# Weighted graph aggregation with residual, then a routed mixture-of-experts feed-forward layer

A Trainium2 kernel in raw Bass, and a series of changes to it. Each change is traced through the code, then its result is given.

The kernel normalises node rows, gathers them per edge group, scales them by edge weight and sums them into `agg_t` through one-hot matmuls, with GpSimd gathering, ACT and DVE splitting rows into high and low parts, and PE summing in four PSUM banks. From round `FUSE` on, each round of seven groups also carries one pair of node tiles through projection, residual, second normalisation and transposition, using `agg_pair`, `z_pair`, `ps_project` and `ps_turn` at index 0. Two late pairs follow the loop, the first at index 1 and the last, a single tile, at index 0. An `Else` branch handles edge lists that are not regular, after which come routing and the expert layers, the latter over `zt_h` and `zt_l`. Every engine has its own instruction list, and counting semaphores such as `z_made`, `z_turned`, `z_high` and `z_low` order them.

## The inputs

The reference program's inputs, by name, type and shape:

~~~text
x: float32 [3125, 256]
src: int32 [50000]
dst: int32 [50000]
edge_weight: float32 [50000]
L0_gnn_weight: float32 [256, 256]
L0_ffn_Wr: float32 [256, 8]
L0_ffn_br: float32 [8]
L0_ffn_W1: float32 [8, 256, 512]
L0_ffn_b1: float32 [8, 512]
L0_ffn_W2: float32 [8, 512, 256]
L0_ffn_b2: float32 [8, 256]
L0_ffn_gamma: float32 [256]
L0_ffn_beta: float32 [256]
~~~

## The kernel

This version passes the check below. Parts that the changes do not touch are left out, as marked.

~~~python
import math
from contextlib import ExitStack
import concourse.bass as bass
from concourse import mybir
ALU = mybir.AluOpType
ACT = mybir.ActivationFunctionType
AX = mybir.AxisListType
F32 = mybir.dt.float32
F32R = mybir.dt.float32r
I32 = mybir.dt.int32
U32 = mybir.dt.uint32
P = 128
EPS = 1e-5
CHUNKS = 4
GROUP = CHUNKS * P
WIN = 40
SLOTS = 7
SUM_BANKS = 4
SUM_GAP = 3
LAG = 3
POOL_TILES = 2
FUSE = 3
FUSE_SLOT = 2
SPAN_TILES = 3
HALVES = 2
TILE_AFTER = (2, 5, 7)
SUM_AFTER = (3, 6, 7)
CAPACITY_FACTOR = 1.25
PREP_SRC, PREP_REL, PREP_FLAG, PREP_ALL = 1, 5, 13, 17
ROUTE_COLS, ROUTE_MAX0, ROUTE_MAX1, ROUTE_TOP, ROUTE_PAIR, ROUTE_DENSE, ROUTE_BIAS = 1, 4, 12, 16, 17, 23, 26
ROOT_MAGIC = float(0x5F3759DF)
NEWTON = 3
NEWTON_STEPS = 3 + 4 * NEWTON
def gnn_moe(nc, x, src, dst, edge_weight, gnn_w, wr, br, w1, b1, w2, b2, gamma, beta, table, out):
# ... lines 35 to 37 left out
    KD = dim // P
    FB = hidden // P
    HB = 2 * FB
# ... lines 41 to 43 left out
    even = full // 16 * 16
    rounds = groups // SLOTS
    assert groups == rounds * SLOTS and groups == full + 1 and groups <= P
    tiles = -(-nodes // P)
    tail = nodes - (tiles - 1) * P
# ... lines 49 to 52 left out
    pairs = tiles // 2
    early = rounds - FUSE
    late = [(k, min(2, tiles - 2 * k), (k - early + 1) % 2) for k in range(early, pairs + 1)]
    assert len(late) == 2 and tiles == 2 * pairs + 1
    first_checked = SLOTS * FUSE + FUSE_SLOT - LAG
    assert first_checked + SLOTS * early == groups - 1
    SPAN = SPAN_TILES * P
    spans = tiles // SPAN_TILES
    assert tiles == spans * SPAN_TILES + 1 and spans % 2 == 0
    tiles_up = (spans + 1) * SPAN_TILES
    LAST = ((1, 0, SPAN_TILES), (0, SPAN_TILES, SPAN_TILES + 1))
    capacity = float(math.ceil(nodes * CAPACITY_FACTOR / experts))
    with ExitStack() as ctx:
        def sb(name, shape, dt=F32):
            return ctx.enter_context(nc.sbuf_tensor(name, shape, dt))
        def sem(name):
            return ctx.enter_context(nc.semaphore(name))
# ... lines 70 to 114 left out
        with ExitStack() as early_ctx:
            def sb1(name, shape, dt=F32):
                return early_ctx.enter_context(nc.sbuf_tensor(name, shape, dt))
# ... lines 118 to 147 left out
            first_i = sb1("first_i", [P, windows], I32)
            first = sb1("first", [P, windows])
            g_key = sb1("g_key", [P, CHUNKS])
            g_idx = sb1("g_idx", [P, 1], I32)
# ... lines 152 to 176 left out
        ps = [ctx.enter_context(nc.psum_tensor(f"ps{i}", [P, 512], F32)) for i in range(3)]
        ps_sum = [ctx.enter_context(nc.psum_tensor(f"ps_sum{i}", [P, 512], F32)) for i in range(SUM_BANKS)]
        ps_r = ctx.enter_context(nc.psum_tensor("ps_r", [P, 512], F32))
# ... lines 180 to 216 left out
        z_made = sem("z_made")
        z_turned = sem("z_turned")
        z_high = sem("z_high")
        z_low = sem("z_low")
        z_counted = sem("z_counted")
        route_v, route_a, route_p = sem("route_v"), sem("route_a"), sem("route_p")
        b1_picked = sem("b1_picked")
# ... lines 224 to 244 left out
        def _(sp):
# ... lines 246 to 251 left out
            for to, of, done, ready in ((src_rows, src, src_in, 2), (wgt_rows, edge_weight, wgt_in, 3),
                                        (dst_rows, dst, dst_in, None)):
                by_group = of[0:full * GROUP].rearrange("(g e) -> g e", e=GROUP)
                if ready is not None:
                    sp.wait_ge(zeroed, ready)
                sp.dma_start(to[0:even, :], by_group[0:even, :]).then_inc(done, 16)
# ... lines 258 to 286 left out
            def store(q, b):
                sp.dma_start(out[bass.ds(SPAN * q, SPAN), :].rearrange("(t p) d -> p t d", p=P),
                             y_out[:, b, :, :]).then_inc(stored[b], 16)
            with sp.Fori(0, spans // 2 - 1) as i:
                for b in range(2):
                    sp.wait_ge(y_made, 2 * i + b + 1)
# ... lines 293 to 302 left out
        def _(pool):
            pool.memset(ident[:, :], 0.0).then_inc(ident_set, 1)
            pool.wait_ge(ident_set, 1)
            pool.affine_select(out=ident[:, :], in_=ident[:, :], compare_op=ALU.not_equal, fill=1.0, base=0,
                               pattern=[[-1, P]], channel_multiplier=1).then_inc(ident_set, 1)
            pool.iota(iota_i[:, :], pattern=[[1, WIN]], base=0, channel_multiplier=0).then_inc(counted, 1)
            pool.iota(first_i[:, :], pattern=[[WIN, windows]], base=0, channel_multiplier=0).then_inc(counted, 1)
            pool.iota(need_i[:, 0:SLOTS * (early + 1)], pattern=[[2 * P, early + 1], [0, SLOTS]], base=2 * P,
                      channel_multiplier=0).then_inc(counted, 1)
            for j, (lo, hi) in enumerate(batches):
# ... lines 313 to 317 left out
            def gather_group(s):
                for c in range(CHUNKS):
                    pool.indirect_dma_start(
                        out=raw[:, s, c, :], out_offset=None, in_=table,
                        in_offset=bass.IndirectOffsetOnAxis(ap=idx_slot[:, s, c:c + 1], axis=0),
                    ).then_inc(gathered[s], 16)
            pool.wait_ge(table_in, 16 * (len(batches) + 1))
            for s in range(SLOTS):
                pool.wait_ge(slot_ready, s + 1)
                gather_group(s)
            with pool.Fori(1, rounds) as i:
                for s in range(SLOTS):
                    pool.wait_ge(slot_ready, SLOTS * i + s + 1)
# ... lines 331 to 334 left out
            with pool.If(flag < 1):
                with pool.Fori(0, groups) as g:
                    for c in range(CHUNKS):
                        pool.wait_ge(gen_idx, CHUNKS * g + c + 1)
# ... lines 339 to 343 left out
            def over(a, n):
                return a.unsqueeze(1).to_broadcast([P, n, dim])
            def add_bias(q, b, n):
                pool.wait_ge(res_made, q + 1)
                pool.tensor_tensor(res[:, b, 0:n, :], res[:, b, 0:n, :], over(bias_b[:, :], n),
                                   ALU.add).then_inc(res_biased, 1)
                at = x_sb[:, SPAN_TILES * q:SPAN_TILES * q + n, :] if isinstance(q, int) else \
                    x_sb[:, bass.ds(SPAN_TILES * q, n), :]
                pool.tensor_tensor(at, at, over(gb[:, dim:2 * dim], n), ALU.add).then_inc(x1_beta, 1)
            def finish(q, b, n, stores):
                y, at = y_out[:, b, 0:n, :], x_sb[:, bass.ds(SPAN_TILES * q, n), :]
                if stores is not None:
                    pool.wait_ge(stored[b], stores)
                pool.wait_ge(o_normed, q + 1)
                pool.tensor_tensor(y, o_t[:, b, 0:n, :], over(gb[:, 0:dim], n), ALU.mult).then_inc(y_gamma, 1)
                pool.wait_ge(y_gamma, q + 2)
                pool.tensor_tensor(y, y, at, ALU.add).then_inc(y_made, 1)
# ... lines 361 to 367 left out
            add_bias(4, 0, SPAN_TILES)
            with pool.Fori(1, spans // 2 - 1) as i:
                for b in range(2):
                    finish(2 * i + b, b, SPAN_TILES, 16 * i)
# ... lines 372 to 374 left out
        def _(act):
            act.wait_ge(constants, 4)
            def root_batch(j):
                lo, hi = batches[j]
                act.wait_ge(n_stat, 2 * j + 2)
                act.activation(n_dev[:, lo:hi], n_mv[:, lo:hi, 1], ACT.Sqrt, bias=eps[:, 0:1]).then_inc(n_rooted, 1)
            def norm_batch(j):
                act.wait_ge(n_scaled, 2 * j + 2)
                for t in range(batches[j][0], batches[j][1] - POOL_TILES):
                    a = act.activation(xn[:, t, :], x_sb[:, t, :], ACT.Identity, bias=n_shift[:, t:t + 1],
                                       scale=n_rstd[:, t:t + 1])
                a.then_inc(n_act, 1)
            root_batch(0)
            for j in range(1, len(batches)):
                root_batch(j)
                norm_batch(j - 1)
            norm_batch(len(batches) - 1)
            def high_rows(i, s, first):
                if not (first and s < SUM_GAP):
                    act.wait_ge(summed, SLOTS * i + s - SUM_GAP + 1)
                act.wait_ge(gathered[s], 16 * CHUNKS * (i + 1))
                if not first:
                    act.sem_inc(passed, 1)
                at = bass.ds(SLOTS * i + s, 1)
                for c in range(CHUNKS):
                    a = act.activation(x_h[:, s % SUM_BANKS, c, :], raw[:, s, c, :], ACT.Copy,
                                       scale=wgt_t[:, at, c:c + 1].rearrange("p a c -> p (a c)"))
                a.then_inc(x_high, 1)
            def copy_pair(k, n, b):
                if isinstance(k, int) and k >= early:
                    act.wait_ge(projected, k - 1)
                act.copy(agg_pair[:, b, :, 0:n * P], agg_t[:, :, bass.ds(2 * P * k, n * P)]).then_inc(copied, 1)
            def root_pair(k, n, b):
                act.wait_ge(t_stat, 2 * k + 2)
                act.activation(t_dev[:, b, 0:n], t_mv[:, b, 0:n, 1], ACT.Sqrt, bias=eps[:, 0:1]).then_inc(t_rooted, 1)
            def norm_pair(k, n, b):
                act.wait_ge(t_scaled, 2 * k + 2)
                if isinstance(k, int) and k >= early:
                    act.wait_ge(z_turned, k - 1)
                for t in range(n):
                    at = bass.ds(2 * k + t, 1)
                    a = act.activation(z_pair[:, b, t, :], x_sb[:, at, :].rearrange("p a d -> p (a d)"),
                                       ACT.Identity, bias=z_shift[:, at], scale=z_rstd[:, at])
                a.then_inc(z_made, 1)
            def high_pair(k, n, b):
                act.wait_ge(z_turned, k + 1)
                act.copy(zt_h[:, :, bass.ds(2 * P * k, n * P)],
                         ps_turn[b][:, 0:KD * n * P].rearrange("p (k n) -> p k n", k=KD)).then_inc(z_high, 1)
            act.wait_ge(evacuated, 3 * CHUNKS)
            for s in range(SLOTS):
                high_rows(0, s, True)
            with act.Fori(1, FUSE) as i:
                for s in range(SLOTS):
                    high_rows(i, s, False)
            act.wait_ge(prep, PREP_FLAG)
            flag = act.value_load(regular[0:1, 0:1])
            def act_fused(i, first):
                for s in range(SLOTS):
                    high_rows(i, s, False)
                    if s == 1 and not first:
                        high_pair(i - FUSE - 1, 2, 0)
                    if s == FUSE_SLOT:
                        act.wait_ge(added, SLOTS * i + s - LAG)
                        act.sem_inc(passed, 1)
                        copy_pair(i - FUSE, 2, 0)
                    if s == 5:
                        root_pair(i - FUSE, 2, 0)
                    if s == 6:
                        norm_pair(i - FUSE, 2, 0)
            def act_late(started):
                q, r = late
                act.wait_ge(added, groups - 1)
                copy_pair(*q)
                act.wait_ge(added, groups)
                copy_pair(*r)
                if started:
                    high_pair(early - 1, 2, 0)
                for stage, pair in ((root_pair, q), (norm_pair, q), (root_pair, r), (norm_pair, r),
                                    (high_pair, q), (high_pair, r)):
                    stage(*pair)
            with act.If(flag > 0):
                act_fused(FUSE, True)
                with act.Fori(FUSE + 1, rounds) as i:
                    act_fused(i, False)
                act_late(True)
            with act.Else():
                with act.Fori(FUSE, rounds) as i:
                    for s in range(SLOTS):
                        high_rows(i, s, False)
                act.wait_ge(summed, groups)
                with act.Fori(0, groups) as g:
                    for c in range(CHUNKS):
                        act.wait_ge(gen_mm, windows * CHUNKS * g + windows * c + 1)
                        act.copy(g_idx[:, 0:1], idx_t[:, bass.ds(g, 1), c:c + 1].rearrange("p a c -> p (a c)")
                                 ).then_inc(gen_idx, 1)
                        act.wait_ge(gen_gather, 16 * CHUNKS * g + 16 * c + 16)
                        act.sem_inc(passed, 1)
                        act.activation(x_h[:, 0, 0, :], raw[:, 0, 0, :], ACT.Copy,
                                       scale=wgt_t[:, bass.ds(g, 1), c:c + 1].rearrange("p a c -> p (a c)")
                                       ).then_inc(gen_high, 1)
                act.wait_ge(gen_done, 1)
                with act.Fori(0, early) as k:
                    copy_pair(k, 2, 0)
                    root_pair(k, 2, 0)
                    norm_pair(k, 2, 0)
                    high_pair(k, 2, 0)
                act_late(False)
            act.activation(spare[:, 0:1], eps[0:1, :], ACT.Exp)
            act.wait_ge(route_v, ROUTE_MAX0)
            act.activation(r_exp[:, :], logit[:, :], ACT.Exp, accum_out=r_s[:, 1:2]).then_inc(route_a, 1)
            act.wait_ge(route_v, ROUTE_MAX1)
# ... lines 486 to 498 left out
            def gelu_span(q, b, cols, free):
                for m in range(HB):
                    n = HB * q + m
                    if m == 0 and free is not None:
                        act.wait_ge(l2_done, free)
                    act.wait_ge(l1_done, n + 1)
                    bias = b1_s[:, m // FB, m % FB:m % FB + 1]
                    act.activation(h_h[:, b, m, 0:cols], ps_hidden[m % 4][:, 0:cols], ACT.Gelu, bias=bias)
                    if not (isinstance(n, int) and n < 2):
                        act.wait_ge(h_low, n - 1)
                    act.activation(h_x[:, m % 2, 0:cols], ps_hidden[m % 4][:, 0:cols], ACT.Gelu,
                                   bias=bias).then_inc(gelu_done, 1)
# ... lines 511 to 514 left out
            gelu_span(1, 1, SPAN, None)
            with act.Fori(1, spans // 2) as i:
                for b in range(2):
                    gelu_span(2 * i + b, b, SPAN, SPAN_TILES * (2 * i + b - 1))
# ... lines 519 to 530 left out
        def _(pe):
            pe.wait_ge(ident_set, 2)
            n = 0
            for rows, wait in ((src_f, (prep, PREP_SRC)), (rel_f, (prep, PREP_REL)), (wgt_rows, (wgt_in, 48)),
                               (dst_f, None)):
                if wait is not None:
                    pe.wait_ge(*wait)
                for c in range(CHUNKS):
# ... lines 539 to 546 left out
            pe.wait_ge(constants, 4)
            pe.matmul(ps_sum[0][:, 0:2 * dim], ones[:, :], gb_row[:, :], start=True, stop=True).then_inc(turned, 1)
            pe.transpose(ps_sum[1][:, 0:experts * FB], b1_rows[:, :],
                         ident[0:experts * FB, 0:experts * FB]).then_inc(turned, 1)
            pe.wait_ge(prep, PREP_ALL)
            pe.matmul(ps_r[:, 0:KD], ident[:, :], zero2[:, :], start=True, stop=False, skip_group_check=True)
            def sum_group(i, s, first):
                g = SLOTS * i + s
                pe.wait_ge(built, g + 1)
                if not (first and s < SUM_GAP):
                    pe.wait_ge(added, g - SUM_GAP + 1)
                pe.wait_ge(x_low, g + 1)
                for k in range(KD):
                    n = 0
                    for part in (x_h, x_l):
                        for c in range(CHUNKS):
                            mm = pe.matmul(ps_sum[s % SUM_BANKS][:, WIN * k:WIN * k + WIN],
                                           part[:, s % SUM_BANKS, c, P * k:P * k + P], onehot[:, s % SUM_BANKS, c, :],
                                           start=(n == 0), stop=(n == 2 * CHUNKS - 1))
                            n += 1
                mm.then_inc(summed, 1)
            def project(k, n, b):
                pe.wait_ge(copied, k + 1)
                if isinstance(k, int) and k >= early:
                    pe.wait_ge(x1_made, k - 1)
                for t in range(n):
                    for h in range(KD):
                        mm = pe.matmul(ps_project[b][:, dim * t:dim * t + dim], agg_pair[:, b, h, P * t:P * t + P],
                                       gw_sb[:, h, :], start=(h == 0), stop=(h == KD - 1))
                mm.then_inc(projected, 1)
            def turn(k, n, b, last=False):
                pe.wait_ge(z_made, k + 1)
                if isinstance(k, int) and k >= early:
                    pe.wait_ge(z_low, k - 1)
                for t in range(n):
                    for h in range(KD):
                        at = P * (n * h + t)
                        mm = pe.transpose(ps_turn[b][:, at:at + P], z_pair[:, b, t, P * h:P * h + P], ident[:, :])
                mm.then_inc(z_turned, 1)
                for t in range(n):
                    for h in range(KD):
                        mm = pe.matmul(ps_r[:, h:h + 1], z_pair[:, b, t, P * h:P * h + P], ones_col[:, :],
                                       start=False, stop=(last and t == n - 1), skip_group_check=True)
                mm.then_inc(z_counted, 1)
            for s in range(SLOTS):
                sum_group(0, s, True)
            with pe.Fori(1, FUSE) as i:
                for s in range(SLOTS):
                    sum_group(i, s, False)
            def pe_fused(i):
                for s in range(SLOTS):
                    sum_group(i, s, False)
                    if s == FUSE_SLOT:
                        project(i - FUSE, 2, 0)
                    if s == SLOTS - 1:
                        turn(i - FUSE, 2, 0)
            def pe_late():
                q, r = late
                project(*q)
                project(*r)
                turn(*q)
                turn(*r, last=True)
            pe.wait_ge(gw_in, 16)
            flag = pe.value_load(regular[0:1, 0:1])
            with pe.If(flag > 0):
                with pe.Fori(FUSE, rounds) as i:
                    pe_fused(i)
                pe_late()
            with pe.Else():
                with pe.Fori(FUSE, rounds) as i:
                    for s in range(SLOTS):
                        sum_group(i, s, False)
                pe.sem_inc(gen_mm, 1)
                with pe.Fori(0, groups) as g:
                    for c in range(CHUNKS):
                        pe.wait_ge(gen_low, CHUNKS * g + c + 1)
                        pe.sem_inc(passed, 1)
                        with pe.Fori(0, windows) as v:
                            step = windows * CHUNKS * g + windows * c + v
                            pe.wait_ge(gen_hot, step + 1)
                            for k in range(KD):
                                for part in (x_h, x_l):
                                    mm = pe.matmul(ps_sum[0][:, WIN * k:WIN * k + WIN],
                                                   part[:, 0, 0, P * k:P * k + P], onehot[:, 0, 0, :],
                                                   start=(part is x_h), stop=(part is x_l))
                            mm.then_inc(gen_mm, 1)
                with pe.Fori(0, early) as k:
                    project(k, 2, 0)
                    turn(k, 2, 0)
                pe_late()
            pe.wait_ge(route_v, ROUTE_COLS)
            for k in range(KD):
                mm = pe.matmul(ps_r[0:1, 8:8 + experts], col_mean[:, k:k + 1], wr_sb[:, k, :],
                               start=(k == 0), stop=(k == KD - 1))
            mm.then_inc(route_p, 1)
            pe.wait_ge(route_v, ROUTE_DENSE)
            pe.matmul(ps_r[:, 16:18], ones[:, :], top_w[:, :], start=True, stop=True).then_inc(route_p, 1)
            pe.matmul(ps_r[0:experts, P:2 * P], dense[:, 0, :], ones[:, :], start=True, stop=True).then_inc(route_p, 1)
            pe.wait_ge(route_v, ROUTE_DENSE + 2)
            pe.matmul(ps_r[:, 256:256 + dim], dense_b[:, :], b2_sb[:, :], start=True, stop=True).then_inc(route_p, 1)
            def block1(q, m, cols, at, first):
                e, f = m // FB, m % FB
                if first:
                    pe.wait_ge(w1_low, HALVES * m // FB + 1)
                if first and m == 3:
                    pe.wait_ge(route_v, ROUTE_BIAS)
                if not (first and m < 4):
                    pe.wait_ge(gelu_done, HB * q + m - 3)
                n = 0
                for wt, z in ((w1_h, zt_h), (w1_h, zt_l), (w1_l, zt_h)):
                    for k in range(KD):
                        mm = pe.matmul(ps_hidden[m % 4][:, 0:cols], wt[:, e, k, f * P:f * P + P], z[:, k, at],
                                       start=(n == 0), stop=(n == 3 * KD - 1))
                        n += 1
                mm.then_inc(l1_done, 1)
            def tile2(q, b, j, first):
                if first and j == 0:
                    pe.wait_ge(w2_low, 2)
                if j == 0:
                    pe.wait_ge(h_low, HB * q + HB)
                if not (first and j < 2):
                    pe.wait_ge(o_made, SPAN_TILES * q + j - 1)
                n = 0
# ... lines 670 to 675 left out
                mm.then_inc(l2_done, 1)
            def layers(q, b, cols, at, first=False):
                for m in range(HB):
                    block1(q, m, cols, at, False)
                    if m in TILE_AFTER:
                        tile2(q - 1, 1 - b, TILE_AFTER.index(m), first)
            for m in range(HB):
                block1(0, m, SPAN, slice(0, SPAN), True)
            layers(1, 1, SPAN, slice(SPAN, 2 * SPAN), first=True)
            with pe.Fori(1, spans // 2) as i:
                for b in range(2):
                    layers(2 * i + b, b, SPAN, bass.ds(2 * SPAN * i + SPAN * b, SPAN))
            layers(spans, 0, P, slice(spans * SPAN, spans * SPAN + P))
            tile2(spans, 0, 0, False)
        @block.vector
        def _(dve):
# ... lines 692 to 701 left out
            def stat_batch(j):
                lo, hi = batches[j]
                dve.wait_ge(x_in[j], 32 if hi == tiles else 16)
                for t in range(lo, hi):
                    bn = dve.bn_stats(n_stats[:, t, :], x_sb[:, t, :])
                bn.then_inc(n_stat, 1)
                dve.wait_ge(n_stat, 2 * j + 1)
                for t in range(lo, hi):
                    bn = dve.bn_aggr(n_mv[:, t, :], n_stats[:, t, :])
                bn.then_inc(n_stat, 1)
            def scale_batch(j):
                lo, hi = batches[j]
                dve.wait_ge(n_rooted, j + 1)
                dve.reciprocal(n_rstd[:, lo:hi], n_dev[:, lo:hi]).then_inc(n_scaled, 1)
                dve.wait_ge(n_scaled, 2 * j + 1)
                dve.scalar_tensor_tensor(out=n_shift[:, lo:hi], in0=n_mv[:, lo:hi, 0], scalar=-1.0,
                                         in1=n_rstd[:, lo:hi], op0=ALU.mult, op1=ALU.mult).then_inc(n_scaled, 1)
# ... lines 719 to 740 left out
            dve.tensor_copy(iota[:, :], iota_i[:, :]).then_inc(counted, 1)
            dve.tensor_copy(first[:, :], first_i[:, :]).then_inc(counted, 1)
            dve.tensor_copy(need_f[:, 0:SLOTS * (early + 1)], need_i[:, 0:SLOTS * (early + 1)]).then_inc(counted, 1)
            n = CHUNKS
            for to in (rel_t, wgt_t, dst_t):
# ... lines 746 to 773 left out
            dve.wait_ge(prep, PREP_ALL)
            def build(i, s, first):
                g = SLOTS * i + s
                if not (first and s < SUM_GAP):
                    dve.wait_ge(summed, g - SUM_GAP + 1)
                dve.tensor_tensor(onehot[:, s % SUM_BANKS, :, :], iota[:, :].unsqueeze(1).to_broadcast([P, CHUNKS, WIN]),
                                  rel_t[:, bass.ds(g, 1), :].rearrange("p a c -> p (a c)").unsqueeze(2).to_broadcast(
                                      [P, CHUNKS, WIN]), ALU.is_equal).then_inc(built, 1)
            def low_rows(i, s):
                g = SLOTS * i + s
                dve.wait_ge(x_high, g + 1)
                at = bass.ds(g, 1)
                for c in range(CHUNKS):
                    lo = dve.scalar_tensor_tensor(out=x_l[:, s % SUM_BANKS, c, :], in0=raw[:, s, c, :],
                                                  scalar=wgt_t[:, at, c:c + 1].rearrange("p a c -> p (a c)"),
                                                  in1=x_h[:, s % SUM_BANKS, c, :].bitcast(F32), op0=ALU.mult, op1=ALU.subtract)
                lo.then_inc(x_low, 1)
                dve.wait_ge(x_low, g + 1)
                dve.sem_inc(passed, 1)
                dve.tensor_copy(idx_slot[:, s, :], idx_t[:, bass.ds(g + SLOTS, 1), :].rearrange("p a c -> p (a c)")
                                ).then_inc(slot_ready, 1)
            def window_of(g):
                return dve.value_load(base_i[0:1, bass.ds(g, 1)], min_val=0, max_val=nodes - 1)
            def add_sums(g, s, base=None):
                if base is None:
                    base = window_of(g)
                dve.wait_ge(summed, g + 1)
                if not (isinstance(g, int) and g == 0):
                    dve.wait_ge(added, g)
                window = agg_t[:, :, bass.ds(base, WIN)]
                dve.tensor_tensor(window, window,
                                  ps_sum[s % SUM_BANKS][:, 0:KD * WIN].rearrange("p (k w) -> p k w", k=KD),
                                  ALU.add).then_inc(added, 1)
            def make_x1(k, n, b):
                at = x_sb[:, bass.ds(2 * k, n), :]
                dve.wait_ge(projected, k + 1)
                dve.tensor_tensor(at, at, ps_project[b][:, 0:n * dim].rearrange("p (t d) -> p t d", t=n),
                                  ALU.add).then_inc(x1_made, 1)
                dve.wait_ge(x1_made, k + 1)
                dve.sem_inc(passed, 1)
                for t in range(n):
                    bn = dve.bn_stats(t_stats[:, b, t, :],
                                      x_sb[:, bass.ds(2 * k + t, 1), :].rearrange("p a d -> p (a d)"))
                bn.then_inc(t_stat, 1)
                dve.wait_ge(t_stat, 2 * k + 1)
                dve.sem_inc(passed, 1)
                for t in range(n):
                    bn = dve.bn_aggr(t_mv[:, b, t, :], t_stats[:, b, t, :])
                bn.then_inc(t_stat, 1)
            def scale_pair(k, n, b):
                at = bass.ds(2 * k, n)
                dve.wait_ge(t_rooted, k + 1)
                dve.reciprocal(z_rstd[:, at], t_dev[:, b, 0:n]).then_inc(t_scaled, 1)
                dve.wait_ge(t_scaled, 2 * k + 1)
                dve.scalar_tensor_tensor(out=z_shift[:, at], in0=t_mv[:, b, 0:n, 0], scalar=-1.0,
                                         in1=z_rstd[:, at], op0=ALU.mult, op1=ALU.mult).then_inc(t_scaled, 1)
            def low_pair(k, n, b):
                dve.wait_ge(z_high, k + 1)
                at = bass.ds(2 * P * k, n * P)
                dve.tensor_tensor(zt_l[:, :, at], ps_turn[b][:, 0:KD * n * P].rearrange("p (k n) -> p k n", k=KD),
                                  zt_h[:, :, at].bitcast(F32), ALU.subtract).then_inc(z_low, 1)
            for s in range(SLOTS):
                build(0, s, True)
                if s >= LAG:
                    add_sums(s - LAG, s - LAG)
                low_rows(0, s)
            def dve_step(i, s):
                build(i, s, False)
                add_sums(SLOTS * i + s - LAG, (s - LAG) % SLOTS)
                low_rows(i, s)
            def last_sums():
                bases = [window_of(g) for g in range(groups - LAG, groups)]
                for g, base in zip(range(groups - LAG, groups), bases):
                    add_sums(g, g % SLOTS, base)
            def dve_late(started):
                q, r = late
                make_x1(*q)
                scale_pair(*q)
                if started:
                    low_pair(early - 1, 2, 0)
                make_x1(*r)
                scale_pair(*r)
                low_pair(*q)
            with dve.Fori(1, FUSE) as i:
                for s in range(SLOTS):
                    dve_step(i, s)
            flag = dve.value_load(regular[0:1, 0:1])
            def dve_fused(i, first):
                for s in range(SLOTS):
                    dve_step(i, s)
                    if s == 2 and not first:
                        low_pair(i - FUSE - 1, 2, 0)
                    if s == 4:
                        make_x1(i - FUSE, 2, 0)
                    if s == 5:
                        scale_pair(i - FUSE, 2, 0)
            with dve.If(flag > 0):
                dve_fused(FUSE, True)
                with dve.Fori(FUSE + 1, rounds) as i:
                    dve_fused(i, False)
                last_sums()
                dve_late(True)
            with dve.Else():
                with dve.Fori(FUSE, rounds) as i:
                    for s in range(SLOTS):
                        dve_step(i, s)
                last_sums()
                with dve.Fori(0, groups) as g:
                    gat = bass.ds(g, 1)
                    rel_g = rel_t[:, gat, :].rearrange("p a c -> p (a c)")
                    dst_g = dst_t[:, gat, :].rearrange("p a c -> p (a c)")
                    dve.tensor_scalar(g_key[:, :], rel_g, float(WIN), None, ALU.is_ge).then_inc(gen_key, 1)
                    dve.wait_ge(gen_key, 3 * g + 1)
                    dve.scalar_tensor_tensor(out=g_key[:, :], in0=dst_g, scalar=1.0, in1=g_key[:, :],
                                             op0=ALU.add, op1=ALU.mult).then_inc(gen_key, 1)
                    dve.wait_ge(gen_key, 3 * g + 2)
                    dve.tensor_scalar(g_key[:, :], g_key[:, :], -1.0, None, ALU.add).then_inc(gen_key, 1)
                    dve.wait_ge(gen_key, 3 * g + 3)
                    for c in range(CHUNKS):
                        done = CHUNKS * g + c
                        dve.wait_ge(gen_high, done + 1)
                        dve.sem_inc(passed, 1)
                        dve.scalar_tensor_tensor(out=x_l[:, 0, 0, :], in0=raw[:, 0, 0, :],
                                                 scalar=wgt_t[:, gat, c:c + 1].rearrange("p a c -> p (a c)"),
                                                 in1=x_h[:, 0, 0, :].bitcast(F32), op0=ALU.mult,
                                                 op1=ALU.subtract).then_inc(gen_low, 1)
                        with dve.Fori(0, windows) as v:
                            step = windows * done + v
                            dve.tensor_scalar(g_hit[:, 0:1], g_key[:, c:c + 1], first[:, bass.ds(v, 1)], None,
                                              ALU.subtract).then_inc(gen_win, 1)
                            dve.wait_ge(gen_win, step + 1)
# ... lines 905 to 912 left out
                dve.sem_inc(gen_done, 1)
                with dve.Fori(0, early) as k:
                    make_x1(k, 2, 0)
                    scale_pair(k, 2, 0)
                    low_pair(k, 2, 0)
                dve_late(False)
            r = late[1]
            count = [0]
            def step(ins):
                count[0] += 1
                ins.then_inc(route_v, 1)
                dve.wait_ge(route_v, count[0])
            dve.wait_ge(z_counted, pairs + 1)
            step(dve.tensor_scalar(col_mean[:, :], ps_r[:, 0:KD], 1.0 / nodes, None, ALU.mult))
            assert count[0] == ROUTE_COLS
# ... lines 928 to 966 left out
            def make_res(q, b):
                if not (isinstance(q, int) and q < 2):
                    dve.wait_ge(o_made, SPAN_TILES * (q - 1))
                    dve.sem_inc(passed, 1)
                for t in range(SPAN_TILES):
                    at = bass.ds(SPAN_TILES * q + t, 1)
                    r = dve.tensor_scalar(res[:, b, t, :], x_sb[:, at, :].rearrange("p a d -> p (a d)"),
                                          z_rstd[:, at], z_shift[:, at], ALU.mult, ALU.add)
                r.then_inc(res_made, 1)
            def low_block(q, b, m, cols):
                dve.wait_ge(gelu_done, HB * q + m + 1)
                dve.tensor_tensor(h_l[:, b, m, 0:cols], h_x[:, m % 2, 0:cols], h_h[:, b, m, 0:cols].bitcast(F32),
                                  ALU.subtract).then_inc(h_low, 1)
            def sum_tile(q, b, j, reused=True):
                if j == 0:
                    dve.wait_ge(res_biased, q + 1)
                    if reused:
                        dve.wait_ge(y_gamma, q)
                dve.wait_ge(l2_done, SPAN_TILES * q + j + 1)
                dve.tensor_tensor(o_t[:, b, j, :], res[:, b, j, :],
                                  ps_sum[(SPAN_TILES * b + j) % SUM_BANKS][:, 0:dim], ALU.add).then_inc(o_made, 1)
            def newton(q, k, ins):
                ins.then_inc(root, 1)
                dve.wait_ge(root, NEWTON_STEPS * q + k + 1)
# ... lines 991 to 1042 left out
            for m in range(HB):
                low_block(1, 1, m, SPAN)
                if m in SUM_AFTER:
                    sum_tile(0, 0, SUM_AFTER.index(m), reused=False)
            make_res(2, 0)
            with dve.Fori(1, spans // 2) as i:
                for b in (1, 0):
                    q = 2 * i - b
# ... lines 1051 to 1061 left out
            def stat_last(n):
                b, lo, hi = LAST[n]
                dve.wait_ge(o_made, tiles - SPAN_TILES - 1 + hi)
                for j in range(lo, hi):
                    bn = dve.bn_stats(last_stats[:, j, :], o_t[:, b, j - lo, :])
                bn.then_inc(last_stat, 1)
                dve.wait_ge(last_stat, 2 * n + 1)
                for j in range(lo, hi):
                    bn = dve.bn_aggr(last_mv[:, j, :], last_stats[:, j, :])
                bn.then_inc(last_stat, 1)
            def scale_last(n):
                b, lo, hi = LAST[n]
                dve.wait_ge(last_rooted, n + 1)
                dve.reciprocal(last_rstd[:, lo:hi], last_dev[:, lo:hi]).then_inc(last_scaled, 1)
                dve.wait_ge(last_scaled, 2 * n + 1)
                dve.scalar_tensor_tensor(out=last_shift[:, lo:hi], in0=last_mv[:, lo:hi, 0], scalar=-1.0,
                                         in1=last_rstd[:, lo:hi], op0=ALU.mult, op1=ALU.mult).then_inc(last_scaled, 1)
            def gamma_last(n, y):
                b, lo, hi = LAST[n]
                dve.wait_ge(last_normed, n + 1)
                dve.tensor_tensor(y, o_t[:, b, 0:hi - lo, :],
                                  gb[:, 0:dim].unsqueeze(1).to_broadcast([P, hi - lo, dim]),
                                  ALU.mult).then_inc(last_gamma, 1)
            def x1_last(n, y):
                b, lo, hi = LAST[n]
                dve.wait_ge(last_gamma, n + 1)
                dve.tensor_tensor(y, y, x_sb[:, tiles - SPAN_TILES - 1 + lo:tiles - SPAN_TILES - 1 + hi, :],
                                  ALU.add).then_inc(last_made, 1)
# ... lines 1090 to 1101 left out
_INS = ["x", "src", "dst", "edge_weight", "L0_gnn_weight", "L0_ffn_Wr", "L0_ffn_br", "L0_ffn_W1", "L0_ffn_b1",
        "L0_ffn_W2", "L0_ffn_b2", "L0_ffn_gamma", "L0_ffn_beta"]
def kernel(**inputs):
# ... lines 1105 to 1107 left out
    from concourse.bass_utils import run_bass_kernel_spmd as _run
    nc = _bacc.Bacc("TRN2", target_bir_lowering=False, num_devices=1)
    arrays, args = {}, []
    for name in _INS:
        a = _np.ascontiguousarray(inputs[name])
        arrays[f"in_{name}_dram"] = a
        args.append(nc.dram_tensor(f"in_{name}_dram", a.shape, _mybir.dt.from_np(a.dtype), kind="ExternalInput").ap())
    out = nc.dram_tensor("out_0_dram", inputs["x"].shape, _mybir.dt.float32, kind="ExternalOutput").ap()
    table = nc.dram_tensor("table", inputs["x"].shape, _mybir.dt.float32).ap()
# ... lines 1117 to 1120 left out
~~~

## The check

Each version is built for the chip and then run in the instruction-level simulator with its race detector on. The run must end, and the outputs must be finite and agree with the reference within bounds. A version can fail by a data race (a PSUM bank conflict among them), a semaphore race, a deadlock, NaN or inf, wrong values, a read of memory that it has not written, or a refusal by the build. The simulator fills memory that was never written with NaN and refuses most reads of bytes that still belong to an earlier tile.

## Change 1, to the kernel above

~~~diff
--- before.py
+++ after.py
@@ -410,7 +410,7 @@
             def norm_pair(k, n, b):
                 act.wait_ge(t_scaled, 2 * k + 2)
                 if isinstance(k, int) and k >= early:
-                    act.wait_ge(z_turned, k - 1)
+                    act.wait_ge(z_counted, k - 1)
                 for t in range(n):
                     at = bass.ds(2 * k + t, 1)
                     a = act.activation(z_pair[:, b, t, :], x_sb[:, at, :].rearrange("p a d -> p (a d)"),
~~~

The change makes the late calls of `norm_pair` wait on `z_counted` instead of `z_turned`, with the same value `k - 1`. Two things are to be checked: whether every PE read of the half of `z_pair` that `norm_pair` rewrites has finished once that wait passes, and whether `z_counted` can reach `k - 1` without work that itself waits on this `norm_pair`.

The asserts on `late` and `tiles` make the late pairs k = `early` with b = 1 and k = `early + 1` with b = 0. Only the second rewrites a half used before: `z_pair[:, 0]`, last read by the turn of pair `early - 1`. `turn` reads it twice, in transposes that end in `mm.then_inc(z_turned, 1)` and in the `ps_r` matmuls that end in `mm.then_inc(z_counted, 1)`. Each pair adds one to either count, and the TensorE page of the Trainium skill states that matmuls complete in program order. `z_counted` at k - 1 = `early` therefore means that both kinds of read of pairs 0 to `early - 1` are over. The first late pair writes `z_pair[:, 1]`, which no loop call of `turn` reads.

The turn of pair `early - 1` stands at slot 6 of the last fused round and waits for `z_made` at `early`. `norm_pair` of that same pair raises it in `act_fused`, ahead of `act_late`. In the other branch, `pe.Fori(0, early)` and ACT's matching loop finish the same pairs first. Neither late `norm_pair` is needed for the count, so the wait ends.

Verdict: it passes the check.

Result: the version passed the check.

## Change 2, to the kernel above

~~~diff
--- before.py
+++ after.py
@@ -447,10 +447,11 @@
                 copy_pair(*q)
                 act.wait_ge(added, groups)
                 copy_pair(*r)
+                root_pair(*q)
+                norm_pair(*q)
                 if started:
                     high_pair(early - 1, 2, 0)
-                for stage, pair in ((root_pair, q), (norm_pair, q), (root_pair, r), (norm_pair, r),
-                                    (high_pair, q), (high_pair, r)):
+                for stage, pair in ((root_pair, r), (norm_pair, r), (high_pair, q), (high_pair, r)):
                     stage(*pair)
             with act.If(flag > 0):
                 act_fused(FUSE, True)
~~~

In `act_late`, the change issues `root_pair` and `norm_pair` of the first late pair before `high_pair(early - 1, 2, 0)` rather than after it. Two things are to be checked: whether `dve_late` raises `t_stat` and `t_scaled` for that pair without first needing `z_high` of pair `early - 1`, and whether `ps_turn[0]` keeps that pair's transposes until the later `high_pair` and `low_pair` have read them.

In `dve_late`, `make_x1(*q)` and `scale_pair(*q)` stand before `low_pair(early - 1, 2, 0)`. `make_x1(*q)` waits for `projected` at `early + 1`; `project(*q)` needs `copied` at `early + 1`, from the first copy in `act_late`, and `x1_made` at `early - 1`, from the rounds. `scale_pair(*q)` waits for `t_rooted` at `early + 1`, which `root_pair(*q)` raises. `norm_pair(*q)` further wants `z_turned` at `early - 1`, also from the rounds. No wait here names `z_high`, so ACT passes both moved stages and reaches `high_pair`. That releases `low_pair(early - 1, 2, 0)`, and DVE goes on to `make_x1(*r)`.

The last fused round filled `ps_turn[0]` with pair `early - 1`. `turn(*q)` has b = 1 and writes `ps_turn[1]`. `turn(*r)` has b = 0 and k = `early + 1`, and `pe.wait_ge(z_low, k - 1)` asks for `early`. `low_pair` of pair `early - 1` raises that value, having waited for `z_high` at `early` from the later `high_pair`. Both readers finish before the overwrite. With `started` false, ACT's stage order is unchanged.

Verdict: it passes the check.

Result: the version passed the check.

## Change 3, to the kernel above

~~~diff
--- before.py
+++ after.py
@@ -858,10 +858,11 @@
                 for s in range(SLOTS):
                     dve_step(i, s)
             flag = dve.value_load(regular[0:1, 0:1])
+            last_bases = [window_of(g) for g in range(groups - LAG, groups)]
             def dve_fused(i, first):
                 for s in range(SLOTS):
                     dve_step(i, s)
-                    if s == 2 and not first:
+                    if s == 3 and not first:
                         low_pair(i - FUSE - 1, 2, 0)
                     if s == 4:
                         make_x1(i - FUSE, 2, 0)
~~~

The change loads the last groups' window bases into `last_bases` ahead of the branch, leaving `last_sums` as printed, and moves `low_pair` in `dve_fused` from slot 2 to slot 3. Two things are to be checked: whether `low_pair` finishes reading `ps_turn[0]` before the next `turn` writes it, and whether `base_i` is complete and registers suffice where `last_bases` is loaded.

Let k = i - 3. `low_pair` of pair k - 1 now follows `dve_step(i, 3)` and waits for `z_high` at k, from ACT's slot 1. `dve_step(i, 3)` has already waited for rows that ACT makes at slot 3, so ACT has issued that copy. The next writer of `ps_turn[0]` is `turn` of pair k at PE slot 6, which waits for `z_made` at k + 1. `norm_pair` of pair k raises it after `t_scaled` at 2k + 2, which comes from `scale_pair` at DVE slot 5, behind `low_pair`. The Trainium skill's PSUM page calls the Vector queue strict FIFO, and `make_x1` at slot 4 has DVE wait for `x1_made` and `t_stat`, raised by ops queued behind `low_pair`, before it issues `scale_pair`. The read is over before the transposes begin.

The new loads sit behind `dve.wait_ge(prep, PREP_ALL)`, and the rounds before them already read `base_i` through `window_of`. They use columns `groups - 3` to `groups - 1`, the ones `last_sums` reads. `last_sums` still loads its own `bases`, so nothing consumes `last_bases`. Its three values are dead once loaded and occupy no register across the loops.

Verdict: it passes the check.

Result: the version passed the check.

## Change 4, on top of change 2

~~~diff
--- before.py
+++ after.py
@@ -410,7 +410,7 @@
             def norm_pair(k, n, b):
                 act.wait_ge(t_scaled, 2 * k + 2)
                 if isinstance(k, int) and k >= early:
-                    act.wait_ge(z_turned, k - 1)
+                    act.wait_ge(z_counted, k - 1)
                 for t in range(n):
                     at = bass.ds(2 * k + t, 1)
                     a = act.activation(z_pair[:, b, t, :], x_sb[:, at, :].rearrange("p a d -> p (a d)"),
@@ -431,12 +431,12 @@
             def act_fused(i, first):
                 for s in range(SLOTS):
                     high_rows(i, s, False)
-                    if s == 1 and not first:
-                        high_pair(i - FUSE - 1, 2, 0)
                     if s == FUSE_SLOT:
                         act.wait_ge(added, SLOTS * i + s - LAG)
                         act.sem_inc(passed, 1)
                         copy_pair(i - FUSE, 2, 0)
+                        if not first:
+                            high_pair(i - FUSE - 1, 2, 0)
                     if s == 5:
                         root_pair(i - FUSE, 2, 0)
                     if s == 6:
@@ -594,25 +594,28 @@
             with pe.Fori(1, FUSE) as i:
                 for s in range(SLOTS):
                     sum_group(i, s, False)
-            def pe_fused(i):
+            def pe_fused(i, first):
                 for s in range(SLOTS):
                     sum_group(i, s, False)
+                    if s == 0 and not first:
+                        turn(i - FUSE - 1, 2, 0)
                     if s == FUSE_SLOT:
                         project(i - FUSE, 2, 0)
-                    if s == SLOTS - 1:
-                        turn(i - FUSE, 2, 0)
-            def pe_late():
+            def pe_late(started):
                 q, r = late
                 project(*q)
                 project(*r)
+                if started:
+                    turn(early - 1, 2, 0)
                 turn(*q)
                 turn(*r, last=True)
             pe.wait_ge(gw_in, 16)
             flag = pe.value_load(regular[0:1, 0:1])
             with pe.If(flag > 0):
-                with pe.Fori(FUSE, rounds) as i:
-                    pe_fused(i)
-                pe_late()
+                pe_fused(FUSE, True)
+                with pe.Fori(FUSE + 1, rounds) as i:
+                    pe_fused(i, False)
+                pe_late(True)
             with pe.Else():
                 with pe.Fori(FUSE, rounds) as i:
                     for s in range(SLOTS):
@@ -634,7 +637,7 @@
                 with pe.Fori(0, early) as k:
                     project(k, 2, 0)
                     turn(k, 2, 0)
-                pe_late()
+                pe_late(False)
             pe.wait_ge(route_v, ROUTE_COLS)
             for k in range(KD):
                 mm = pe.matmul(ps_r[0:1, 8:8 + experts], col_mean[:, k:k + 1], wr_sb[:, k, :],
@@ -850,19 +853,20 @@
                 q, r = late
                 make_x1(*q)
                 scale_pair(*q)
+                make_x1(*r)
                 if started:
                     low_pair(early - 1, 2, 0)
-                make_x1(*r)
                 scale_pair(*r)
                 low_pair(*q)
             with dve.Fori(1, FUSE) as i:
                 for s in range(SLOTS):
                     dve_step(i, s)
             flag = dve.value_load(regular[0:1, 0:1])
+            last_bases = [window_of(g) for g in range(groups - LAG, groups)]
             def dve_fused(i, first):
                 for s in range(SLOTS):
                     dve_step(i, s)
-                    if s == 2 and not first:
+                    if s == 3 and not first:
                         low_pair(i - FUSE - 1, 2, 0)
                     if s == 4:
                         make_x1(i - FUSE, 2, 0)
~~~

The change defers each fused `turn` to the next round's slot 0, and the last one to `pe_late`, moves `high_pair` and `low_pair` later, reorders the late stages, switches `norm_pair` to `z_counted`, and loads `last_bases` early. Two things are to be checked: whether all readers of `z_pair` and `ps_turn[0]` finish before `norm_pair` and `turn` rewrite them, and whether the waits in `pe_late`, `act_late` and `dve_late` form no cycle.

Let k = i - 3. PE runs `turn` of pair k - 1 at slot 0 and `project` of pair k at slot 2. `norm_pair` of pair k needs `t_scaled` at 2k + 2, hence `make_x1` and `projected` at k + 1. Matmuls complete in program order (the Trainium skill's TensorE page), so the earlier turn's reads of `z_pair` are over. `turn` of pair k needs `z_made` at k + 1, raised at ACT slot 6, behind `high_pair` at slot 2 and, through `scale_pair` at DVE slot 5, behind `low_pair` at slot 3. Late, `norm_pair(*r)` asks for `z_counted` at `early`, and `turn(*r)` for `z_low` at `early`.

In `pe_late` both projects need only ACT's copies and `x1_made` from the rounds. `turn(early - 1, 2, 0)` needs `z_made` at `early`, from the last round. `norm_pair(*q)` needs `z_counted` at `early - 1`, from that round's slot 0, and `scale_pair(*q)`. `high_pair`, then `low_pair` of pair `early - 1` follow; `make_x1(*r)` precedes that `low_pair`, so `root_pair(*r)`, `scale_pair(*r)` and `norm_pair(*r)` proceed. No wait points back. `last_bases` feeds nothing.

Verdict: it passes the check.

Result: the version passed the check.

## Change 5, on top of change 4

~~~diff
--- before.py
+++ after.py
@@ -410,7 +410,7 @@
             def norm_pair(k, n, b):
                 act.wait_ge(t_scaled, 2 * k + 2)
                 if isinstance(k, int) and k >= early:
-                    act.wait_ge(z_counted, k - 1)
+                    act.wait_ge(z_turned, k - 1)
                 for t in range(n):
                     at = bass.ds(2 * k + t, 1)
                     a = act.activation(z_pair[:, b, t, :], x_sb[:, at, :].rearrange("p a d -> p (a d)"),
@@ -846,8 +846,7 @@
                 add_sums(SLOTS * i + s - LAG, (s - LAG) % SLOTS)
                 low_rows(i, s)
             def last_sums():
-                bases = [window_of(g) for g in range(groups - LAG, groups)]
-                for g, base in zip(range(groups - LAG, groups), bases):
+                for g, base in zip(range(groups - LAG, groups), last_bases):
                     add_sums(g, g % SLOTS, base)
             def dve_late(started):
                 q, r = late
~~~

The change returns the late wait in `norm_pair` from `z_counted` to `z_turned` and makes `last_sums` use the preloaded `last_bases`. Two things are to be checked: whether the values in `last_bases` stay valid through the loops until `last_sums` uses them in either branch, and whether the `ps_r` matmuls of `turn(early - 1, 2, 0)` finish reading `z_pair` before `norm_pair` of the last pair rewrites it.

`last_bases` holds three `value_load` results for groups `groups - 3` to `groups - 1`, taken behind `dve.wait_ge(prep, PREP_ALL)` and ahead of `dve.If(flag > 0)`, so either branch has them. The loops obtain their own bases from `window_of` inside `add_sums` and assign nothing to these three. `last_sums` passes each to the group it was loaded for. This place holds.

`norm_pair(*r)` has k = `early + 1` and b = 0, so it rewrites `z_pair[:, 0]`. In `turn(early - 1, 2, 0)`, the last transpose brings `z_turned` to `early`; only afterwards do 2 * KD matmuls into `ps_r` read the same half and bring `z_counted` to `early`. The wait is now for `z_turned` at `early`, met before those matmuls finish. The other wait, `t_scaled` at 2k + 2, leads through `make_x1(*r)` to `project(*r)`, which `pe_late` issues ahead of that turn. On DVE, `scale_pair(*r)` also stands behind `low_pair(early - 1, 2, 0)`, but that leads through `high_pair` to `z_turned` at `early` again. Every chain stops at the last transpose, so the ACT write of `z_pair` races with the `ps_r` matmuls that read it.

Verdict: it fails with a data race.

Result: the version failed with a data race.

~~~text
RaceCondition: Single-core race (core 0)
WRITE(z_pair) without proper synchronization with prior op READ(z_pair) which is PE instruction #1724, but this WRITE is only synchronized with PE instructions through #1723.
Prior Instruction I-2607 :  PE Matmult out=[dt.float32@ps_r_set:[[512, 128], [1, 1]]] in=[dt.float32@ones_col_set:[[1, 128], [1, 1]], dt.float32@z_pair_set:[[1024, 128], [1, 128]]] start_tensor_calc=False stop_tensor_calc=False tile_size=(128, 128) tile_position=(0, 0) 
Current Instruction I-1246 : ACT Activation wait:S[z_turned]>=11 out=[dt.float32@z_pair_set:[[1024, 128], [1, 256]]] in=[dt.float32@x_sb_set+6144:[[6912, 128], [1, 256]], dt.float32@z_shift_set+24:[[27, 128], [1, 1]], dt.float32@z_rstd_set+24:[[27, 128], [1, 1]], 0] func=ActivationFunctionType.Identity  update:S[z_made]++1
~~~
